# Edge-gather layers: batched record loads, whole-group one-hot construction on the Vector engine, and fewer one-hot and PSUM slots with running-count semaphores

A Trainium2 kernel in raw Bass, reviewed for correctness before it was run.

## The reference

~~~python
import numpy as np
import jax
import jax.numpy as jnp
def _softmax(x, axis=-1):
    return jax.nn.softmax(x, axis=axis)
def _gelu(x):
    return jax.nn.gelu(x, approximate=True)
def _silu(x):
    return jax.nn.silu(x)
def _sigmoid(x):
    return jax.nn.sigmoid(x)
def _layernorm(x, axis=-1, eps=1e-05):
    m = jnp.mean(x, axis=axis, keepdims=True)
    v = jnp.var(x, axis=axis, keepdims=True)
    return (x - m) / jnp.sqrt(v + eps)
def _scatter_add(tgt, idx, src, axis=0):
    return tgt.at[idx].add(src)
def _segment_sum(src, seg, n):
    return jax.ops.segment_sum(src, seg, n)
kernel_name = 'mk_gnn_preln_d4_gnn_r8_d707d7'
def setup_inputs(seed: int=0):
    np.random.seed(seed)
    _w = jnp.asarray
    def _rec_inputs():
        import jax
        import jax.numpy as jnp
        _gk = jax.random.key(seed)
        x = -0.000202 + 1 * jax.random.normal(jax.random.fold_in(_gk, 1), (12500, 64), jnp.float32)
        src = jax.random.randint(jax.random.fold_in(_gk, 2), (400000,), 0, 12500, jnp.int32)
        dst = jnp.minimum((12500 * jax.random.uniform(jax.random.fold_in(_gk, 3), (400000,)) ** 2.0).astype(jnp.int32), 99999)
        _o = jnp.argsort(dst, stable=True)
        src = src[_o]
        dst = dst[_o]
        edge_attr_16 = 0.000312547 + 1.00004 * jax.random.normal(jax.random.fold_in(_gk, 12), (400000, 16), jnp.float32)
        edge_attr_64 = -6.74381e-05 + 0.999835 * jax.random.normal(jax.random.fold_in(_gk, 13), (400000, 64), jnp.float32)
        edge_type_16 = jax.random.randint(jax.random.fold_in(_gk, 15), (400000,), 0, 16, jnp.int32)
        edge_weight1 = jax.random.uniform(jax.random.fold_in(_gk, 16), (400000, 1), jnp.float32, 0.0, 1)
        return (x, src, dst, edge_attr_16, edge_attr_64, edge_type_16, edge_weight1)
    x, src, dst, edge_attr_16, edge_attr_64, edge_type_16, edge_weight1 = _rec_inputs()
    def _L0_gnn_setup():
        import jax, jax.numpy as jnp
        import numpy as np
        N_NODES = 12500
        N_EDGES = 400000
        IN_FEAT = 64
        OUT_FEAT = 64
        NUM_RELS = 16
        key = jax.random.key(seed)
        k1, k2, k3, k4, k5, k6 = jax.random.split(key, 6)
        h = jax.random.normal(k1, (N_NODES, IN_FEAT), dtype=jnp.float32)
        weight = jax.random.normal(k2, (NUM_RELS, IN_FEAT, OUT_FEAT), dtype=jnp.float32) * 0.1
        norm = jax.random.uniform(k3, (N_EDGES, 1), dtype=jnp.float32)
        src = jax.random.randint(k4, (N_EDGES,), 0, N_NODES, dtype=jnp.int32)
        dst = jax.random.randint(k5, (N_EDGES,), 0, N_NODES, dtype=jnp.int32)
        rel_type = jax.random.randint(k6, (N_EDGES,), 0, NUM_RELS, dtype=jnp.int32)
        return {'h': h, 'weight': weight, 'norm': norm, 'src': src, 'dst': dst, 'rel_type': rel_type}
    _L0_gnn_all = _L0_gnn_setup()
    _L0_gnn_in = {k: v for k, v in _L0_gnn_all.items() if k in ('weight',)}
    del _L0_gnn_all
    def _L1_gnn_setup():
        import jax, jax.numpy as jnp
        import numpy as np
        N_NODES = 6250
        N_EDGES = 156250
        D_NODE = 64
        D_EDGE = 64
        M_OUT = 64
        U_OUT = 64
        key = jax.random.key(seed)
        k1, k2, k3, k4, k5, k6 = jax.random.split(key, 6)
        H = jax.random.normal(k1, (N_NODES, D_NODE), dtype=jnp.float32)
        Xe = jax.random.normal(k2, (N_EDGES, D_EDGE), dtype=jnp.float32)
        id_Xe = jax.random.randint(k3, (2, N_EDGES), 0, N_NODES, dtype=jnp.int64)
        M_W = jax.random.normal(k4, (M_OUT, D_NODE + D_EDGE), dtype=jnp.float32) * 0.05
        M_b = jnp.zeros((M_OUT,), dtype=jnp.float32)
        U_W = jax.random.normal(k5, (U_OUT, D_NODE + M_OUT), dtype=jnp.float32) * 0.05
        U_b = jnp.zeros((U_OUT,), dtype=jnp.float32)
        return {'H': H, 'Xe': Xe, 'id_Xe': id_Xe, 'M_W': M_W, 'M_b': M_b, 'U_W': U_W, 'U_b': U_b}
    _L1_gnn_all = _L1_gnn_setup()
    _L1_gnn_in = {k: v for k, v in _L1_gnn_all.items() if k in ('M_W', 'M_b', 'U_W', 'U_b')}
    del _L1_gnn_all
    def _L2_gnn_setup():
        import jax, jax.numpy as jnp
        import numpy as np
        N_NODES = 6250
        N_EDGES = 100000
        D_IN = 64
        D_OUT = 64
        NUM_RELS = 16
        key = jax.random.key(seed)
        k1, k2, k3, k4, k5 = jax.random.split(key, 5)
        feat = jax.random.normal(k1, (N_NODES, D_IN), dtype=jnp.float32)
        weight = jax.random.normal(k2, (NUM_RELS, D_IN, D_OUT), dtype=jnp.float32) * 0.05
        src = jax.random.randint(k3, (N_EDGES,), 0, N_NODES, dtype=jnp.int32)
        dst = jax.random.randint(k4, (N_EDGES,), 0, N_NODES, dtype=jnp.int32)
        etypes = jax.random.randint(k5, (N_EDGES,), 0, NUM_RELS, dtype=jnp.int32)
        return {'feat': feat, 'weight': weight, 'src': src, 'dst': dst, 'etypes': etypes}
    _L2_gnn_all = _L2_gnn_setup()
    _L2_gnn_in = {k: v for k, v in _L2_gnn_all.items() if k in ('weight',)}
    del _L2_gnn_all
    def _L3_gnn_setup():
        import jax, jax.numpy as jnp
        import numpy as np
        N_NODES = 12500
        N_EDGES = 125000
        DIM = 64
        EDGE_DIM = 16
        LN_EPS = 1e-05
        key = jax.random.key(seed)
        ks = jax.random.split(key, 12)
        s = 1.0 / np.sqrt(DIM)
        se = 1.0 / np.sqrt(EDGE_DIM)
        return {'x': jax.random.normal(ks[0], (N_NODES, DIM), dtype=jnp.float32), 'edge_index': jax.random.randint(ks[1], (2, N_EDGES), 0, N_NODES, dtype=jnp.int64), 'edge_attr': jax.random.normal(ks[2], (N_EDGES, EDGE_DIM), dtype=jnp.float32), 'eps': jnp.asarray(0.0, dtype=jnp.float32), 'We': jax.random.uniform(ks[3], (EDGE_DIM, DIM), jnp.float32, -se, se), 'be': jax.random.uniform(ks[4], (DIM,), jnp.float32, -se, se), 'W1': jax.random.uniform(ks[5], (DIM, DIM), jnp.float32, -s, s), 'b1': jax.random.uniform(ks[6], (DIM,), jnp.float32, -s, s), 'W2': jax.random.uniform(ks[7], (DIM, DIM), jnp.float32, -s, s), 'b2': jax.random.uniform(ks[8], (DIM,), jnp.float32, -s, s), 'gamma': jnp.ones((DIM,), dtype=jnp.float32), 'beta': jnp.zeros((DIM,), dtype=jnp.float32)}
    _L3_gnn_all = _L3_gnn_setup()
    _L3_gnn_in = {k: v for k, v in _L3_gnn_all.items() if k in ('eps', 'We', 'be', 'W1', 'b1', 'W2', 'b2', 'gamma', 'beta')}
    del _L3_gnn_all
    return {'x': x, 'src': src, 'dst': dst, 'edge_attr_16': edge_attr_16, 'edge_attr_64': edge_attr_64, 'edge_type_16': edge_type_16, 'edge_weight1': edge_weight1, 'L0_gnn_weight': _L0_gnn_in['weight'], 'L1_gnn_M_W': _L1_gnn_in['M_W'], 'L1_gnn_M_b': _L1_gnn_in['M_b'], 'L1_gnn_U_W': _L1_gnn_in['U_W'], 'L1_gnn_U_b': _L1_gnn_in['U_b'], 'L2_gnn_weight': _L2_gnn_in['weight'], 'L3_gnn_eps': _L3_gnn_in['eps'], 'L3_gnn_We': _L3_gnn_in['We'], 'L3_gnn_be': _L3_gnn_in['be'], 'L3_gnn_W1': _L3_gnn_in['W1'], 'L3_gnn_b1': _L3_gnn_in['b1'], 'L3_gnn_W2': _L3_gnn_in['W2'], 'L3_gnn_b2': _L3_gnn_in['b2'], 'L3_gnn_gamma': _L3_gnn_in['gamma'], 'L3_gnn_beta': _L3_gnn_in['beta']}
def reference(x, src, dst, edge_attr_16, edge_attr_64, edge_type_16, edge_weight1, L0_gnn_weight, L1_gnn_M_W, L1_gnn_M_b, L1_gnn_U_W, L1_gnn_U_b, L2_gnn_weight, L3_gnn_eps, L3_gnn_We, L3_gnn_be, L3_gnn_W1, L3_gnn_b1, L3_gnn_W2, L3_gnn_b2, L3_gnn_gamma, L3_gnn_beta):
    import jax
    import jax.numpy as jnp
    def _L0_gnn_ref(h, weight, norm, src, dst, rel_type):
        import jax, jax.numpy as jnp
        import numpy as np
        N_NODES = 12500
        N_EDGES = 400000
        IN_FEAT = 64
        OUT_FEAT = 64
        NUM_RELS = 16
        n_nodes = h.shape[0]
        transformed = jnp.einsum('nd,rdo->nro', h, weight)
        msg = transformed[src, rel_type] * norm
        agg = jax.ops.segment_sum(msg, dst, num_segments=n_nodes)
        return jax.nn.relu(agg)
    def _L1_gnn_ref(H, Xe, id_Xe, M_W, M_b, U_W, U_b):
        import jax, jax.numpy as jnp
        import numpy as np
        N_NODES = 6250
        N_EDGES = 156250
        D_NODE = 64
        D_EDGE = 64
        M_OUT = 64
        U_OUT = 64
        features = H[id_Xe[0]]
        M_in = jnp.concatenate([features, Xe], axis=1)
        Y = jax.nn.relu(M_in @ M_W.T + M_b)
        Z = jax.ops.segment_sum(Y, id_Xe[1], num_segments=H.shape[0])
        U_in = jnp.concatenate([H, Z], axis=1)
        H_next = jax.nn.relu(U_in @ U_W.T + U_b)
        return H_next
    def _L2_gnn_ref(feat, weight, src, dst, etypes):
        import jax, jax.numpy as jnp
        import numpy as np
        N_NODES = 6250
        N_EDGES = 100000
        D_IN = 64
        D_OUT = 64
        NUM_RELS = 16
        num_rels = weight.shape[0]
        h_src = feat[src]
        msg = jnp.zeros((h_src.shape[0], weight.shape[2]), dtype=feat.dtype)
        for r in range(num_rels):
            mask = etypes == r
            msg = msg + h_src * mask[:, None].astype(feat.dtype) @ weight[r]
        out = jax.ops.segment_sum(msg, dst, num_segments=feat.shape[0])
        return out
    def _L3_gnn_ref(x, edge_index, edge_attr, eps, We, be, W1, b1, W2, b2, gamma, beta):
        import jax, jax.numpy as jnp
        import numpy as np
        N_NODES = 12500
        N_EDGES = 125000
        DIM = 64
        EDGE_DIM = 16
        LN_EPS = 1e-05
        i, j = (edge_index[0], edge_index[1])
        msg = x[j] + (edge_attr @ We + be)
        agg = jax.ops.segment_sum(msg, i, num_segments=x.shape[0])
        h = (1.0 + eps) * x + agg
        out = jax.nn.relu(h @ W1 + b1) @ W2 + b2
        mu = jnp.mean(out, axis=-1, keepdims=True)
        var = jnp.var(out, axis=-1, keepdims=True)
        return (out - mu) * jax.lax.rsqrt(var + LN_EPS) * gamma + beta
    edge_index = jnp.stack([src, dst])
    h = jnp.maximum(_layernorm(x, axis=-1), 0.0)
    x = x + _L0_gnn_ref(h, L0_gnn_weight, edge_weight1, src, dst, edge_type_16)
    h = jnp.maximum(_layernorm(x, axis=-1), 0.0)
    x = x + _L1_gnn_ref(h, edge_attr_64, edge_index, L1_gnn_M_W, L1_gnn_M_b, L1_gnn_U_W, L1_gnn_U_b)
    h = jnp.maximum(_layernorm(x, axis=-1), 0.0)
    x = x + _L2_gnn_ref(h, L2_gnn_weight, src, dst, edge_type_16)
    h = jnp.maximum(_layernorm(x, axis=-1), 0.0)
    x = x + _L3_gnn_ref(h, edge_index, edge_attr_16, L3_gnn_eps, L3_gnn_We, L3_gnn_be, L3_gnn_W1, L3_gnn_b1, L3_gnn_W2, L3_gnn_b2, L3_gnn_gamma, L3_gnn_beta)
    return x
_drawn_inputs = setup_inputs
def setup_inputs(seed=0):
    import zlib
    import numpy as np
    out = dict(_drawn_inputs(seed))
    spreads = {'L1_gnn_M_b': (0.0, 0.1),
     'L1_gnn_U_b': (0.0, 0.293),
     'L3_gnn_gamma': (1.0, 0.2),
     'L3_gnn_beta': (0.0, 0.718)}
    factors = {'L3_gnn_b1': 57.222, 'L3_gnn_b2': 26.544, 'edge_attr_16': 2.86, 'L3_gnn_We': 2.903}
    for name, (base, spread) in spreads.items():
        noise = np.random.default_rng([zlib.crc32(name.encode()), seed]).standard_normal(out[name].shape)
        drawn = base * np.exp(spread * noise) if base else spread * noise
        out[name] = jnp.asarray(drawn.astype(out[name].dtype))
    for name, factor in factors.items():
        out[name] = (out[name] * factor).astype(out[name].dtype)
    return out
~~~

## The kernel before

This version passed the check below.

Parts that the change does not touch are left out, as marked.

~~~python
from contextlib import ExitStack
import concourse.bass as bass
from concourse import mybir
F32 = mybir.dt.float32
BF16 = mybir.dt.bfloat16
I32 = mybir.dt.int32
ALU = mybir.AluOpType
ACT = mybir.ActivationFunctionType
AX = mybir.AxisListType
P = 128
N = 12500
E = 400000
D = 64
R = 16
FE = 16
NB = -(-N // P)
COLS = E // P
G = 8
RING = 4
TILES = -(-((E + NB * (P - 1)) // P) // (G * RING)) * G * RING
GROUPS = TILES // G
SLOTS = TILES * P
NPAD = NB * P
QT = 4
RING2 = 8
QUADS = -(-((E + NB * (QT * P - 1)) // (QT * P)) // (G // QT * RING2)) * (G // QT * RING2)
GROUPS2 = QUADS * QT // G
SLOTS2 = QUADS * QT * P
EPS = 1e-5
ARENA = 53200
R_GIDX, R_SRC, R_SLOT = 0, 1, 2
R_W, R_DSTL = 3, 4
R_ONE, R_EA, R_SRCL = 5, 6, 22
R_Q = 24
RW = 88
MW = D + 1 + FE
PARTS = 3
ROW = PARTS * MW + 1
SKIP = 1 << 20
CG = 5
SG = 5
SIT = COLS // (CG * SG)
RG = 6
RS = 8
AHEAD = 2
KEYS = 2
EQ = 3 * P
EW = EQ + CG * FE
WIDE = KEYS * NB
DV = 86
SPARE = -(-NB // G)
def peeled(engine, count, step):
    step(0)
    with engine.Fori(1, count) as i:
        step(i)
def wait_earlier(engine, semaphore, value):
    if not isinstance(value, int) or value > 0:
        engine.wait_ge(semaphore, value)
class Semaphores:
    def __init__(self, nc):
        self.nc, self.taken = nc, []
    def __call__(self, name):
        self.taken.append(self.nc.alloc_semaphore(name=name))
        return self.taken[-1]
    def end_stage(self):
        self.nc.clear_and_free_semaphores(self.taken)
        self.taken = []
        self.nc.all_engine_barrier()
class Buffers:
    def __init__(self, arena, at=0):
        self.arena, self.at = arena, at
    def take(self, words, dt=F32):
        ap = self.arena[:, self.at:self.at + words]
        self.at += words
        return ap if dt == F32 else ap.bitcast(dt)
def build(nc, a, out):
    ctx = ExitStack()
    with ctx:
        sem = Semaphores(nc)
        rec = nc.dram_tensor("rec", (SLOTS + SPARE * G * P, RW), F32).ap()
        rec2 = nc.dram_tensor("rec2", (SLOTS2, ROW), BF16).ap()
        table = nc.dram_tensor("table", (NPAD, R * D), F32).ap()
        ptable = nc.dram_tensor("ptable", (NPAD, D), F32).ap()
        arena = ctx.enter_context(nc.sbuf_tensor("arena", [P, ARENA], F32))
        consts = Buffers(arena)
        iotaf = consts.take(P)
        ident = consts.take(P)
        iotab = consts.take(P // 2, BF16)
# ... lines 89 to 95 left out
        psum = ctx.enter_context(nc.psum_tensor("psum", [P, 4096], F32))
# ... lines 97 to 129 left out
def starts_stage(nc, sem, a, b, psum, iotaf, ident, iotab, identb, ones, pidx, epsc, blkd, blks,
# ... lines 131 to 146 left out
    FULL = E // (G * P)
    FILLS = (GROUPS - FULL) * G + (GROUPS2 - FULL) * (G // QT)
# ... lines 149 to 153 left out
    TC, QC = ([(c, min(512, n - c)) for c in range(0, n, 512)] for n in (TILES, QUADS))
# ... lines 155 to 161 left out
    with nc.Block() as block:
# ... lines 163 to 180 left out
        @block.gpsimd
        def _(pool):
            nc.gpsimd.iota(iotaf, [[1, P]], base=0, channel_multiplier=0, allow_small_or_imprecise_dtypes=True).then_inc(s_iota, 1)
            nc.gpsimd.iota(pidx, [[0, 1]], base=0, channel_multiplier=1, allow_small_or_imprecise_dtypes=True).then_inc(s_iota, 1)
            nc.gpsimd.iota(nums, [[1, NB + 1]], base=0, channel_multiplier=0, allow_small_or_imprecise_dtypes=True).then_inc(s_iota, 1)
# ... lines 186 to 204 left out
        def _(pe):
            pe.wait_ge(s_cnt, 1)
            nc.tensor.matmul(pre, tri, cnt, start=True, stop=True)
            nc.tensor.matmul(tot, ones, cnt, start=True, stop=True).then_inc(s_pre, 1)
            pe.wait_ge(s_tge, 1)
            for c, w in QC:
                last_quads = nc.tensor.matmul(qps[:, c:c + w], ones, qge[:, c:c + w], start=True, stop=True)
            last_quads.then_inc(s_tps, 1)
            for j, (c, w) in enumerate(TC):
                if j == 0:
                    pe.wait_ge(s_tge, 2)
                if j >= 2:
                    pe.wait_ge(s_blk, j)
                nc.tensor.matmul(tps[j % 2][:, 0:w], ones, tge[:, c:c + w], start=True, stop=True).then_inc(s_tps, 1)
        @block.vector
        def _(dve):
# ... lines 221 to 264 left out
            link(v.tensor_tensor(cnt[:, NB:WIDE], gs[:, 0:NB], gs[:, 1:NB + 1], ALU.subtract))
            v.tensor_scalar(cnt[:, DV:WIDE], cnt[:, DV:WIDE], 0.5, None, ALU.mult).then_inc(s_cnt, 1)
            dve.wait_ge(s_pre, 1)
            quantum = (P, QT * P)
# ... lines 269 to 284 left out
            link(v.tensor_scalar(l2[:, :, 0:1], ti3[:, 0:NB], G.bit_length() - 1, None, ALU.arith_shift_right))
            v.tensor_scalar(l2[:, :, 1:2], ti3[:, 0:NB], G - 1, None, ALU.bitwise_and).then_inc(s_last, 1)
            link(v.tensor_scalar(q2[:, :, 0:1], ti3[:, NB:WIDE], (G // QT).bit_length() - 1, None, ALU.arith_shift_right))
            link(v.tensor_scalar(q2[:, :, 1:2], ti3[:, NB:WIDE], G // QT - 1, None, ALU.bitwise_and))
# ... lines 289 to 291 left out
            for k in range(KEYS):
                link(v.tensor_tensor(wide[:, part[k]], incl[:, part[k]], ident[:, 0:NB], ALU.mult))
                link(v.tensor_reduce(col[k], wide[:, part[k]], AX.X, ALU.add))
            v.tensor_scalar(qge, tio[:, 0:QUADS], col[1], None, ALU.is_ge).then_inc(s_tge, 1)
            v.tensor_scalar(tge, tio, col[0], None, ALU.is_ge).then_inc(s_tge, 1)
            dve.wait_ge(s_tps, 1)
            v.tensor_scalar(blks, qps, -float(1 + P - NB), float(MW), ALU.add, ALU.mult).then_inc(s_blk, 1)
            for j, (c, w) in enumerate(TC):
                dve.wait_ge(s_tps, j + 2)
                v.tensor_scalar(blkd[:, c:c + w], tps[j % 2][:, 0:w], -float(1 + P - NB), float(D),
                                ALU.add, ALU.mult).then_inc(s_blk, 1)
            dve.wait_ge(s_blk, len(TC) + 1)
def record_stage(nc, sem, a, b, psum, iotaf, ident, identb, epsc, ints, flts, srcl, keys, off, padq, lasts, x, rec, rec2, table):
# ... lines 305 to 338 left out
    TAKES = 3
    with nc.Block() as block:
        @block.sync
        def _(sp):
# ... lines 343 to 346 left out
            for k in range(CG):
                sp.dma_start(biasq[:, k * D:(k + 1) * D], a["mb"].to_broadcast([P, D])).then_inc(s_w, 16)
            def load(i, g):
                wait_earlier(sp, s_q[g], i)
# ... lines 351 to 451 left out
        def _(act):
            act.wait_ge(s_const, 1)
            def step(i, block=True):
                for g in range(SG):
# ... lines 456 to 462 left out
                    nc.scalar.copy(r[:, :, R_SRCL:R_SRCL + 1], srcl[:, bass.ds(c, CG)].rearrange("p (j o) -> p j o", o=1))
                    act.wait_ge(s_ld[g], i * 16 + 16)
                    nc.scalar.copy(r[:, :, R_EA:R_EA + FE], edge[g][:, EQ:EW].rearrange("p (j f) -> p j f", f=FE)).then_inc(s_av[g], 1)
                    if g == 3 and block:
# ... lines 467 to 469 left out
            step(0, block=False)
            act.wait_ge(s_sum, 1)
            nc.scalar.activation(small[2], small[1], ACT.Sqrt, bias=epsc, scale=1.0 / D).then_inc(s_std, 1)
            act.wait_ge(s_v, LN_LINKS + 1)
# ... lines 474 to 479 left out
        def _(dve):
# ... lines 481 to 486 left out
            def one_hots(m, g):
                keyw = keys[:, bass.ds(m * (CG * KEYS), CG * KEYS)].rearrange("p (t o) -> p t o", o=1).to_broadcast([P, CG * KEYS, NB])
                v.tensor_tensor(buf[g].rearrange("p (t w) -> p t w", w=NB), numsw, keyw, ALU.is_equal).then_inc(s_hot, 1)
            def take(m, g, n):
                dve.wait_ge(s_run, m * TAKES + n + 1)
# ... lines 492 to 494 left out
                v.tensor_tensor(prod[g][:, 2 * n * WIDE:2 * n * WIDE + w], run[:, 0:w], buf[g][:, 2 * n * WIDE:2 * n * WIDE + w],
                                ALU.mult).then_inc(s_sel, 1)
            def reduce(m, g):
                dve.wait_ge(s_sel, m * TAKES + TAKES)
                v.tensor_reduce(posf[:, g * CG * KEYS:(g + 1) * CG * KEYS], prod[g].rearrange("p (t w) -> p t w", w=NB),
                                AX.X, ALU.add).then_inc(s_red, 1)
            ORDERS = 6
            def order(i):
# ... lines 503 to 507 left out
                dve.wait_ge(s_ord, i * ORDERS + 3)
                v.tensor_scalar(addr, addr, 0x7FFFFC00, None, ALU.bitwise_and).then_inc(s_ord, 1)
                dve.wait_ge(s_ord, i * ORDERS + 4)
                v.tensor_tensor(addr, addr, lane, ALU.bitwise_or).then_inc(s_ord, 1)
                dve.wait_ge(s_ord, i * ORDERS + 5)
                v.tensor_tensor(addr, addr, low, ALU.bitwise_or).then_inc(s_ord, 1)
                dve.wait_ge(s_ord, i * ORDERS + 6)
            def step(i, block=True, ranks=True, ahead=True):
                for g in range(SG):
                    m = (i + 1) * SG + g
# ... lines 518 to 529 left out
                    v.tensor_tensor(r[:, :, R_Q:RW], psq[g % 2].rearrange("p (j f) -> p j f", f=D),
                                    biasq.rearrange("p (j f) -> p j f", f=D), ALU.add).then_inc(s_qv[g], 1)
                    if ranks:
                        take(m, g, 2)
# ... lines 534 to 554 left out
            for g in range(SG):
                last = v.memset(recs[g], 1.0)
            last.then_inc(s_const, 1)
            v.memset(x, 0.0).then_inc(s_z, 1)
            dve.wait_ge(s_const, 1)
            dve.wait_ge(s_w, 16 * (2 + CG))
            step(0, block=False)
# ... lines 562 to 570 left out
        @block.gpsimd
        def _(pool):
            def step(i):
                for g in range(SG):
                    pool.wait_ge(s_av[g], i + 1)
                    pool.wait_ge(s_qv[g], i + 1)
                    pool.sem_inc(s_begun)
                    for j in range(CG):
                        nc.gpsimd.indirect_dma_start(rec, bass.IndirectOffsetOnAxis(ap=stage[g][:, j:j + 1], axis=0),
                                                     recs[g][:, j * RW:(j + 1) * RW], None).then_inc(s_sc[g], 16)
            peeled(pool, SIT, step)
            for g in range(SG):
                pool.wait_ge(s_sc[g], SIT * 16 * CG)
            pool.wait_ge(s_out, NB * 16)
LN_LINKS = 6
def layer_norm(nc, dve, link, s_sum, s_std, n, src, xc, sq, small, relu, blocks=NB):
    v = nc.vector
    s3 = src.rearrange("p (b f) -> p b f", f=D)
# ... lines 589 to 594 left out
    link(v.tensor_tensor(sq, xc, xc, ALU.mult))
    v.tensor_reduce(var, q3, AX.X, ALU.add).then_inc(s_sum, 1)
    dve.wait_ge(s_std, n)
    link(v.reciprocal(rs, rs))
    if relu:
        link(v.scalar_tensor_tensor(c3, c3, 0.0, wide(rs), ALU.max, ALU.mult))
    else:
        link(v.tensor_tensor(c3, c3, wide(rs), ALU.mult))
def tables_stage(nc, sem, a, name, b, psum, identb, epsc, x, acc, h, how, weight, dest, hparts):
    width = weight.shape[1] if weight is not None else 0
    sq = b.take(NB * D)
# ... lines 606 to 618 left out
    with nc.Block() as block:
# ... lines 620 to 633 left out
        @block.gpsimd
        def _(pool):
            if width:
                pool.wait_ge(s_h, 1)
                def step(i):
                    for k in range(2):
                        wait_earlier(pool, s_t[k], i)
                        pool.sem_inc(s_begun)
                        at = i * (2 * PARTS * D) + k * PARTS * D
# ... lines 643 to 646 left out
        def _(act):
            act.wait_ge(s_sum, 1)
            nc.scalar.activation(small[2], small[1], ACT.Sqrt, bias=epsc, scale=1.0 / D).then_inc(s_std, 1)
            if width:
                def step(i):
                    for k in range(2):
                        act.wait_ge(s_mm[k], i + 1)
                        wait_earlier(act, s_out[k], i * 16)
                        nc.scalar.copy(tb[k][:, 0:half], ps_m[k][:, 0:half]).then_inc(s_ca[k], 1)
                peeled(act, NB // 2, step)
        @block.tensor
        def _(pe):
# ... lines 659 to 663 left out
            def products(i, k):
# ... lines 665 to 669 left out
                for n, (left, right) in enumerate(pairs):
                    for c in range(0, width, half):
                        last = nc.tensor.matmul(ps_m[k][:, c:c + half], left, right[:, c:c + half], start=n == 0, stop=n == len(pairs) - 1)
                last.then_inc(s_mm[k], 1)
            if width:
                pe.wait_ge(s_wp, 2)
# ... lines 676 to 685 left out
        def _(dve):
            v = nc.vector
            chain = [0]
            def link(ins):
                chain[0] += 1
                ins.then_inc(s_v, 1)
                dve.wait_ge(s_v, chain[0])
            if width:
                dve.wait_ge(s_w, 32)
                link(v.tensor_copy(wparts[0], w))
                link(v.tensor_tensor(wrest, w, wparts[0], ALU.subtract))
                link(v.tensor_copy(wparts[1], wrest))
                link(v.tensor_tensor(wparts[2], wrest, wparts[1], ALU.subtract))
                v.tensor_copy(wmixed[0:D, :], wparts[0][0:D, :]).then_inc(s_wp, 1)
                v.tensor_copy(wmixed[D:P, :], wparts[1][D:P, :]).then_inc(s_wp, 1)
            if how == "relu":
                link(v.scalar_tensor_tensor(x, acc, 0.0, x, ALU.max, ALU.add))
            elif how == "add":
                link(v.tensor_tensor(x, x, acc, ALU.add))
            layer_norm(nc, dve, link, s_sum, s_std, 1, x, h, sq, small, True)
            h3, rest = h.rearrange("p (b f) -> p b f", f=D), sq.rearrange("p (b f) -> p b f", f=D)
            p4 = hparts.rearrange("p (b k f) -> p b k f", k=PARTS, f=D)
            link(v.tensor_copy(p4[:, :, 0, :], h3))
            link(v.tensor_tensor(rest, h3, p4[:, :, 0, :], ALU.subtract))
            link(v.tensor_copy(p4[:, :, 1, :], rest))
            link(v.tensor_tensor(p4[:, :, 2, :], rest, p4[:, :, 1, :], ALU.subtract))
            v.sem_inc(s_h)
            def copy_turned(i, k):
                dve.wait_ge(s_t[k], i + 1)
                wait_earlier(dve, s_mm[k], i)
                v.tensor_copy(ht[k], ps_t[k]).then_inc(s_tc[k], 1)
            def copy_product(i, k):
                if width > 512:
                    dve.wait_ge(s_mm[k], i + 1)
                    wait_earlier(dve, s_out[k], i * 16)
                    v.tensor_copy(tb[k][:, half:width], ps_m[k][:, half:width]).then_inc(s_cv[k], 1)
            if width:
                def step(i, more=True):
                    copy_turned(i, 1)
                    copy_product(i, 0)
                    if more:
                        copy_turned(i + 1, 0)
                    copy_product(i, 1)
                copy_turned(0, 0)
                peeled(dve, last_pair, step)
                step(last_pair, False)
def gather_layer(nc, sem, name, b, psum, iotaf, blkd, acc, rec, table, field, weighted, relu_q):
    recs, rows, hot = ([b.take(G * n) for _ in range(RG)] for n in (RW, D, P))
    s_ld, s_g, s_hot, s_mm, s_sum, s_msg = ([sem(f"{name}_{n}{q}") for q in range(RG)] for n in ("ld", "g", "hot", "mm", "sum", "msg"))
    s_add = [sem(f"{name}_add{j}") for j in range(G)]
    s_zero, s_begun = sem(f"{name}_zero"), sem(f"{name}_begun")
    recg = rec.rearrange("(g p j) w -> g p (j w)", p=P, j=G)
    tab = table if table.shape[1] == D else table.rearrange("n (r f) -> (n r) f", f=D)
    ps = [psum[:, 512 * q:512 * (q + 1)] for q in range(RG)]
    TURNS, REST = GROUPS // RG, GROUPS % RG
    with nc.Block() as block:
        @block.sync
        def _(sp):
            def step(i, groups=RG):
                for q in range(groups):
                    wait_earlier(sp, s_g[q], i * (16 * G))
                    wait_earlier(sp, s_hot[q], i)
                    if relu_q:
                        wait_earlier(sp, s_sum[q], i)
                    sp.dma_start(recs[q], recg[bass.ds(i * RG + q, 1)].rearrange("o p w -> (o p) w")).then_inc(s_ld[q], 16)
            peeled(sp, TURNS, step)
            step(TURNS, REST)
        @block.gpsimd
        def _(pool):
            def step(i, groups=RG):
                for q in range(groups):
                    idx = recs[q].bitcast(I32).rearrange("p (j w) -> p j w", w=RW)
                    pool.wait_ge(s_ld[q], i * 16 + 16)
                    wait_earlier(pool, s_mm[q], i)
                    pool.sem_inc(s_begun)
                    for j in range(G):
                        nc.gpsimd.indirect_dma_start(rows[q][:, j * D:(j + 1) * D], None, tab,
                                                     bass.IndirectOffsetOnAxis(ap=idx[:, j, field:field + 1], axis=0)).then_inc(s_g[q], 16)
            peeled(pool, TURNS, step)
            step(TURNS, REST)
        @block.vector
        def _(dve):
            v = nc.vector
            regs = [dve.alloc_register(f"{name}_at{j}") for j in range(G)]
            v.memset(acc, 0.0).then_inc(s_zero, 1)
            dve.wait_ge(s_zero, 1)
            def one_hots(i, q):
                r = recs[q].rearrange("p (j w) -> p j w", w=RW)
                dve.wait_ge(s_ld[q], i * 16 + 16)
                wait_earlier(dve, s_mm[q], i)
                for j in range(G):
                    last = v.tensor_scalar(hot[q][:, j * P:(j + 1) * P], iotaf, r[:, j, R_DSTL:R_DSTL + 1],
                                           r[:, j, R_W:R_W + 1] if weighted else None,
                                           ALU.is_equal, *([ALU.mult] if weighted else []))
                last.then_inc(s_hot[q], 1)
            def add_group(i, q):
                dve.load(regs, blkd[0:1, bass.ds(i * (RG * G) + q * G, G)])
                ats = [dve.snap(reg, min_val=0, max_val=(NB - 1) * D) for reg in regs]
                dve.wait_ge(s_mm[q], i + 1)
                n = i * RG + q
                if not isinstance(n, int):
                    n = dve.snap(n, min_val=1, max_val=GROUPS)
                for j in range(G):
                    block_sum = acc[:, bass.ds(ats[j], D)]
                    if j == 0:
                        wait_earlier(dve, s_add[G - 1], n)
                    elif j == 1:
                        n1 = n + 1
                        if not isinstance(n1, int):
                            n1 = dve.snap(n1, min_val=1, max_val=GROUPS)
                        dve.wait_ge(s_add[0], n1)
                    else:
                        dve.wait_ge(s_add[j - 1], n1)
                    v.tensor_tensor(block_sum, block_sum, ps[q][:, j * D:(j + 1) * D], ALU.add).then_inc(s_add[j], 1)
            def add_terms(i, q):
                r = recs[q].rearrange("p (j w) -> p j w", w=RW)
                mine = rows[q].rearrange("p (j f) -> p j f", f=D)
                dve.wait_ge(s_g[q], i * (16 * G) + 16 * G)
                v.tensor_tensor(mine, mine, r[:, :, R_Q:RW], ALU.add).then_inc(s_sum[q], 1)
            def step(i, groups=RG, ahead=True):
                for q in range(groups):
                    if ahead:
                        one_hots(i + (q + AHEAD) // RG, (q + AHEAD) % RG)
                    if relu_q:
                        add_terms(i, q)
                    if q:
                        add_group(i, q - 1)
                    elif not isinstance(i, int) or i:
                        add_group(i - 1, RG - 1)
            for q in range(AHEAD):
                one_hots(0, q)
            peeled(dve, TURNS, step)
            step(TURNS, REST, ahead=False)
            add_group(TURNS, REST - 1)
        @block.scalar
        def _(act):
            if relu_q:
                def step(i, groups=RG):
                    for q in range(groups):
                        act.wait_ge(s_sum[q], i + 1)
                        nc.scalar.activation(rows[q], rows[q], ACT.Relu).then_inc(s_msg[q], 1)
                peeled(act, TURNS, step)
                step(TURNS, REST)
        @block.tensor
        def _(pe):
            def step(i, groups=RG):
                for q in range(groups):
                    pe.wait_ge(s_hot[q], i + 1)
                    if relu_q:
                        pe.wait_ge(s_msg[q], i + 1)
                    else:
                        pe.wait_ge(s_g[q], i * (16 * G) + 16 * G)
                    wait_earlier(pe, s_add[G - 1], (i - 1) * RG + (q + 1))
                    for j in range(G):
                        last = nc.tensor.matmul(ps[q][:, j * D:(j + 1) * D], hot[q][:, j * P:(j + 1) * P],
                                                rows[q][:, j * D:(j + 1) * D], start=True, stop=True)
                    last.then_inc(s_mm[q], 1)
            peeled(pe, TURNS, step)
            step(TURNS, REST)
def update_stage(nc, sem, a, b, psum, ident, x, acc, h):
    uw, ub = b.take(D), b.take(D)
    cat, ct = ([b.take(P) for _ in range(2)] for _ in range(2))
    pos = [b.take(D) for _ in range(2)]
    s_w, s_cat, s_t, s_ct, s_mm, s_b, s_x = (sem(f"u_{n}") for n in ("w", "cat", "t", "ct", "mm", "b", "x"))
    ps_t = [psum[:, 512 * k:512 * k + P] for k in range(2)]
    ps_m = [psum[:, 1024 + 512 * k:1024 + 512 * k + D] for k in range(2)]
    with nc.Block() as block:
        @block.sync
        def _(sp):
            sp.dma_start(uw, a["uw"]).then_inc(s_w, 16)
            sp.dma_start(ub, a["ub"].to_broadcast([P, D])).then_inc(s_w, 16)
        @block.scalar
        def _(act):
            def step(i):
                for k in range(2):
                    wait_earlier(act, s_t, i * 2 + k)
                    nc.scalar.copy(cat[k][:, 0:D], h[:, bass.ds(i * (2 * D) + k * D, D)])
                    nc.scalar.copy(cat[k][:, D:P], acc[:, bass.ds(i * (2 * D) + k * D, D)]).then_inc(s_cat, 1)
                    act.wait_ge(s_t, i * 2 + (k + 1))
                    wait_earlier(act, s_mm, i * 2 + k)
                    nc.scalar.copy(ct[k], ps_t[k]).then_inc(s_ct, 1)
            peeled(act, NB // 2, step)
        @block.tensor
        def _(pe):
            pe.wait_ge(s_w, 32)
            def step(i):
                for k in range(2):
                    pe.wait_ge(s_cat, i * 2 + (k + 1))
                    nc.tensor.transpose(ps_t[k], cat[k], ident).then_inc(s_t, 1)
                    pe.wait_ge(s_ct, i * 2 + (k + 1))
                    wait_earlier(pe, s_b, i * 2 + k)
                    nc.tensor.matmul(ps_m[k], ct[k], uw, start=True, stop=True).then_inc(s_mm, 1)
            peeled(pe, NB // 2, step)
        @block.vector
        def _(dve):
            v = nc.vector
            dve.wait_ge(s_w, 32)
            def step(i):
                for k in range(2):
                    xb = x[:, bass.ds(i * (2 * D) + k * D, D)]
                    dve.wait_ge(s_mm, i * 2 + (k + 1))
                    wait_earlier(dve, s_x, i * 2 + k)
                    v.tensor_tensor(pos[k], ps_m[k], ub, ALU.add).then_inc(s_b, 1)
                    dve.wait_ge(s_b, i * 2 + (k + 1))
                    v.scalar_tensor_tensor(xb, pos[k], 0.0, xb, ALU.max, ALU.add).then_inc(s_x, 1)
            peeled(dve, NB // 2, step)
def scatter_messages(nc, sem, b, psum, iotaf, identb, blkd, hparts, spare, rec, rec2):
    HW = PARTS * D
    TERM = 1 + FE
# ... lines 895 to 907 left out
    TURNS, REST = GROUPS // RS, GROUPS % RS
# ... lines 909 to 912 left out
    with nc.Block() as block:
        @block.sync
        def _(sp):
            def step(i, groups=RS):
                for q in range(groups):
                    wait_earlier(sp, s_sc[q], i * (16 * G))
                    sp.dma_start(recs[q], recg[bass.ds(i * RS + q, 1)].rearrange("o p w -> (o p) w")).then_inc(s_ld[q], 16)
            peeled(sp, TURNS, step)
            step(TURNS, REST)
        @block.gpsimd
        def _(pool):
            def step(i, groups=RS):
                for q in range(groups):
                    idx = recs[q].bitcast(I32).rearrange("p (j w) -> p j w", w=RW)
                    pool.wait_ge(s_r, i * RS + (q + 1))
                    pool.wait_ge(s_f, i * RS + (q + 1))
                    pool.sem_inc(s_begun)
                    for j in range(G):
                        nc.gpsimd.indirect_dma_start(rec2, bass.IndirectOffsetOnAxis(ap=idx[:, j, R_SLOT:R_SLOT + 1], axis=0),
                                                     rows[q][:, j * ROW:(j + 1) * ROW], None,
                                                     bounds_check=SLOTS2 - 1, oob_is_err=False).then_inc(s_sc[q], 16)
            peeled(pool, TURNS, step)
            step(TURNS, REST)
            for q in range(RS):
                pool.wait_ge(s_sc[q], (TURNS + (q < REST)) * 16 * G)
        @block.vector
        def _(dve):
            v = nc.vector
            v.tensor_copy(iotap, iotaf).then_inc(s_const, 1)
            dve.wait_ge(s_const, 1)
            def one_hots(i, q):
                r = recs[q].rearrange("p (j w) -> p j w", w=RW)
                terms = r[:, :, R_ONE:R_ONE + TERM]
                dve.wait_ge(s_ld[q], i * 16 + 16)
                v.tensor_tensor(hot[q].rearrange("p (j w) -> p j w", w=P), iotas,
                                r[:, :, R_DSTL:R_DSTL + 1].to_broadcast([P, G, P]), ALU.is_equal).then_inc(s_hot, 1)
                v.tensor_tensor(leftj[q], terms, upper(recs[q], RW)[:, :, R_ONE:R_ONE + TERM], ALU.subtract).then_inc(s_left, 1)
                dve.wait_ge(s_left, i * RS + (q + 1))
                v.tensor_tensor(rowj[q][:, :, D:MW], leftj[q], upper(left[q], TERM), ALU.subtract)
            def take_group(i, q):
                dve.wait_ge(s_mm, i * RS + (q + 1))
                v.tensor_copy(rowj[q][:, :, 0:PARTS * MW].rearrange("p j (k w) -> p j k w", w=MW)[:, :, :, 0:D],
                              ps_m.rearrange("p (j k f) -> p j k f", k=4, f=D)[:, :, 0:PARTS, :]).then_inc(s_r, 1)
            def step(i, groups=RS):
                for q in range(groups):
                    if groups == RS or q + AHEAD < groups:
# ... lines 959 to 965 left out
        def _(act):
            def step(i, groups=RS):
                for q in range(groups):
                    n = i * RS + q
                    act.wait_ge(s_ld[q], i * 16 + 16)
                    nc.scalar.copy(rowj[q][:, :, 2 * MW + D:ROW], upper(recs[q], RW)[:, :, R_ONE:R_SRCL + 1])
                    act.wait_ge(s_left, n + 1)
                    nc.scalar.copy(rowj[q][:, :, MW + D:2 * MW], upper(left[q], TERM)).then_inc(s_f, 1)
                    act.wait_ge(s_t, n + 1)
                    wait_earlier(act, s_mm, n - 1)
                    nc.scalar.copy(hot_t[q % 2], ps_t[q % 2]).then_inc(s_tc, 1)
            peeled(act, TURNS, step)
            step(TURNS, REST)
        @block.tensor
        def _(pe):
            regs = [pe.alloc_register(f"m_in{j}") for j in range(G)]
            def turn(i, q):
                n = i * RS + q
                pe.wait_ge(s_hot, n + 1)
                wait_earlier(pe, s_tc, n - 1)
                for j in range(G):
                    last = nc.tensor.transpose(ps_t[q % 2][:, j * P:(j + 1) * P], hot[q][:, j * P:(j + 1) * P], identb)
                last.then_inc(s_t, 1)
            def take(i, q):
# ... lines 990 to 994 left out
                for j in range(G):
                    last = nc.tensor.matmul(ps_m[:, j * 256:j * 256 + HW], hot_t[q % 2][:, j * P:(j + 1) * P],
                                            hparts[:, bass.ds(ats[j] * PARTS, HW)], start=True, stop=True)
                last.then_inc(s_mm, 1)
            def step(i, groups=RS):
                for q in range(groups):
                    if groups == RS or q + 1 < groups:
# ... lines 1002 to 1006 left out
def source_sums(nc, sem, b, psum, iotab, blks, acc2, rec2):
# ... lines 1008 to 1012 left out
    GQ = G // QT
    ps = [[psum[:, 512 * (GQ * q + u):512 * (GQ * q + u) + MW] for u in range(GQ)] for q in range(RING)]
    with nc.Block() as block:
        @block.sync
        def _(sp):
            def step(i):
                for q in range(RING2):
                    wait_earlier(sp, s_mm[q], i)
                    sp.dma_start(rows[q], rec2g[bass.ds(i * RING2 + q, 1)].rearrange("o p w -> (o p) w")).then_inc(s_ld[q], 16)
            peeled(sp, GROUPS2 // RING2, step)
        @block.vector
        def _(dve):
            v = nc.vector
            regs = [dve.alloc_register(f"c_at{j}") for j in range(RING2 * GQ)]
            v.memset(acc2, 0.0).then_inc(s_add, 1)
            def add_group(i, q):
                if q == 0:
                    dve.load(regs, blks[0:1, bass.ds(i * (RING2 * GQ), RING2 * GQ)])
                ats = [dve.snap(regs[q * GQ + u], min_val=0, max_val=(NB - 1) * MW) for u in range(GQ)]
                dve.wait_ge(s_mm[q], i + 1)
                for u in range(GQ):
                    block_sum = acc2[:, bass.ds(ats[u], MW)]
                    dve.wait_ge(s_add, i * (RING2 * GQ) + (q * GQ + u + 1))
                    v.tensor_tensor(block_sum, block_sum, ps[q % RING][u], ALU.add).then_inc(s_add, 1)
            def step(i):
                for q in range(RING2):
                    dve.wait_ge(s_place[q], i + 1)
                    wait_earlier(dve, s_mm[q], i)
                    for j in range(G):
                        last = v.tensor_scalar(hot[q][:, j * P:(j + 1) * P], iotab, place[q][:, j:j + 1], None, ALU.is_equal)
                    last.then_inc(s_hot[q], 1)
                    if q >= 2:
                        add_group(i, q - 2)
# ... lines 1046 to 1051 left out
        def _(act):
            def step(i):
                for q in range(RING2):
                    act.wait_ge(s_ld[q], i * 16 + 16)
                    wait_earlier(act, s_hot[q], i)
                    nc.scalar.copy(place[q].rearrange("p (j o) -> p j o", o=1),
                                   rows[q].rearrange("p (j w) -> p j w", w=ROW)[:, :, ROW - 1:ROW]).then_inc(s_place[q], 1)
            peeled(act, GROUPS2 // RING2, step)
        @block.tensor
        def _(pe):
            def step(i):
                for q in range(RING2):
                    pe.wait_ge(s_hot[q], i + 1)
                    wait_earlier(pe, s_add, i * (RING2 * GQ) + ((q - RING + 1) * GQ + 1))
                    for j in range(G):
                        for k in range(PARTS):
                            at = j * ROW + k * MW
                            last = nc.tensor.matmul(ps[q % RING][j // QT], hot[q][:, j * P:(j + 1) * P], rows[q][:, at:at + MW],
                                                    start=j % QT == 0 and k == 0, stop=j % QT == QT - 1 and k == PARTS - 1)
                    last.then_inc(s_mm[q], 1)
            peeled(pe, GROUPS2 // RING2, step)
def last_stage(nc, sem, a, b, psum, ident, epsc, x, acc, h, acc2, out):
# ... lines 1074 to 1076 left out
    BL = 7
# ... lines 1078 to 1085 left out
    with nc.Block() as block:
        @block.sync
        def _(sp):
# ... lines 1089 to 1094 left out
            for t, n in ((b2, "b2"), (gam, "gamma"), (bet, "beta")):
                sp.dma_start(t, a[n].to_broadcast([P, D])).then_inc(s_w, 16)
            sp.dma_start(ep, a["eps"].to_broadcast([P, 1])).then_inc(s_w, 16)
            sp.wait_ge(s_x, 1)
            sp.dma_start(out[0:whole * P, :].rearrange("(b p) f -> p b f", p=P), x3[:, 0:whole, :]).then_inc(s_out, 16)
# ... lines 1100 to 1102 left out
        def _(dve):
# ... lines 1104 to 1116 left out
            def step(i):
# ... lines 1118 to 1120 left out
                v.scalar_tensor_tensor(mb.rearrange("p (b f) -> p b f", f=D), h3[:, at, :], ep, a3[:, at, 0:D],
                                       ALU.mult, ALU.add).then_inc(s_m, 1)
                dve.wait_ge(s_a, i + 1)
                wait_earlier(dve, s_u, i)
# ... lines 1125 to 1127 left out
                dve.wait_ge(s_o, i + 1)
                v.tensor_tensor(o3[:, at, :], ps_o[:, 0:BL * D].rearrange("p (b f) -> p b f", f=D), bias, ALU.add).then_inc(s_ob, 1)
            peeled(dve, steps, step)
            dve.wait_ge(s_ob, steps)
# ... lines 1132 to 1134 left out
            link(v.tensor_tensor(h3, h3, wide(bet), ALU.add))
            v.tensor_tensor(x, x, h, ALU.add).then_inc(s_x, 1)
        @block.scalar
        def _(act):
# ... lines 1139 to 1182 left out
def kernel(x, src, dst, edge_attr_16, edge_attr_64, edge_type_16, edge_weight1, L0_gnn_weight, L1_gnn_M_W,
# ... lines 1184 to 1211 left out
    for name, value in arrays.items():
        value = np.ascontiguousarray(value)
        in_map["in_" + name] = value
        aps[name] = nc.dram_tensor("in_" + name, value.shape, mybir.dt.from_np(value.dtype), kind="ExternalInput").ap()
    result = nc.dram_tensor("result", (N, D), F32, kind="ExternalOutput").ap()
# ... lines 1217 to 1220 left out
~~~

## The change

The change makes the edge-gather layers cheaper per group. Records for four groups now arrive in one DMA, and the ring of gathered rows deepens from six groups to twelve. One-hot matrices are built for all eight tiles of a group with one or two broadcast tensor operations, reading the lane numbers from a PSUM copy. Five rotating one-hot buffers and PSUM banks hold the work between Vector and Tensor engines, and single counters `s_mm` and `s_msg` replace the per-slot semaphores.

~~~diff
--- before.py
+++ after.py
@@ -39,9 +39,11 @@
 SKIP = 1 << 20
 CG = 5
 SG = 5
 SIT = COLS // (CG * SG)
-RG = 6
+RG = 12
+LG = 4
+SB = 5
 RS = 8
 AHEAD = 2
 KEYS = 2
 EQ = 3 * P
@@ -729,35 +731,42 @@
                 copy_turned(0, 0)
                 peeled(dve, last_pair, step)
                 step(last_pair, False)
 def gather_layer(nc, sem, name, b, psum, iotaf, blkd, acc, rec, table, field, weighted, relu_q):
-    recs, rows, hot = ([b.take(G * n) for _ in range(RG)] for n in (RW, D, P))
-    s_ld, s_g, s_hot, s_mm, s_sum, s_msg = ([sem(f"{name}_{n}{q}") for q in range(RG)] for n in ("ld", "g", "hot", "mm", "sum", "msg"))
+    loads = [b.take(LG * G * RW) for _ in range(RG // LG)]
+    recs = [loads[q // LG][:, q % LG * G * RW:(q % LG + 1) * G * RW] for q in range(RG)]
+    rows = [b.take(G * D) for _ in range(RG)]
+    hot = [b.take(G * P) for _ in range(SB)]
+    assert b.at <= ARENA - NB * D
+    s_ld = [sem(f"{name}_ld{k}") for k in range(RG // LG)]
+    s_g, s_hot, s_sum = ([sem(f"{name}_{n}{q}") for q in range(RG)] for n in ("g", "hot", "sum"))
     s_add = [sem(f"{name}_add{j}") for j in range(G)]
-    s_zero, s_begun = sem(f"{name}_zero"), sem(f"{name}_begun")
-    recg = rec.rearrange("(g p j) w -> g p (j w)", p=P, j=G)
+    s_const, s_begun, s_is, s_mm, s_msg = (sem(f"{name}_{n}") for n in ("const", "begun", "is", "mm", "msg"))
+    recg = rec.rearrange("(g p j) w -> p g (j w)", p=P, j=G)
     tab = table if table.shape[1] == D else table.rearrange("n (r f) -> (n r) f", f=D)
-    ps = [psum[:, 512 * q:512 * (q + 1)] for q in range(RG)]
+    ps = [psum[:, 512 * k:512 * (k + 1)] for k in range(SB)]
+    iotap = psum[:, 512 * SB:512 * SB + P]
+    iotas = iotap.rearrange("p (o w) -> p o w", o=1).to_broadcast([P, G, P])
+    same = psum[:, 512 * (SB + 1):512 * (SB + 1) + G * P]
     TURNS, REST = GROUPS // RG, GROUPS % RG
     with nc.Block() as block:
         @block.sync
         def _(sp):
             def step(i, groups=RG):
-                for q in range(groups):
-                    wait_earlier(sp, s_g[q], i * (16 * G))
-                    wait_earlier(sp, s_hot[q], i)
-                    if relu_q:
-                        wait_earlier(sp, s_sum[q], i)
-                    sp.dma_start(recs[q], recg[bass.ds(i * RG + q, 1)].rearrange("o p w -> (o p) w")).then_inc(s_ld[q], 16)
+                for k in range(groups // LG):
+                    for q in range(k * LG, (k + 1) * LG):
+                        wait_earlier(sp, s_g[q], i * (16 * G))
+                    wait_earlier(sp, s_sum[q] if relu_q else s_hot[q], i)
+                    sp.dma_start(loads[k].rearrange("p (g w) -> p g w", g=LG), recg[:, bass.ds(i * RG + k * LG, LG), :]).then_inc(s_ld[k], 16)
             peeled(sp, TURNS, step)
             step(TURNS, REST)
         @block.gpsimd
         def _(pool):
             def step(i, groups=RG):
                 for q in range(groups):
                     idx = recs[q].bitcast(I32).rearrange("p (j w) -> p j w", w=RW)
-                    pool.wait_ge(s_ld[q], i * 16 + 16)
-                    wait_earlier(pool, s_mm[q], i)
+                    pool.wait_ge(s_ld[q // LG], i * 16 + 16)
+                    wait_earlier(pool, s_mm, (i - 1) * RG + (q + 1))
                     pool.sem_inc(s_begun)
                     for j in range(G):
                         nc.gpsimd.indirect_dma_start(rows[q][:, j * D:(j + 1) * D], None, tab,
                                                      bass.IndirectOffsetOnAxis(ap=idx[:, j, field:field + 1], axis=0)).then_inc(s_g[q], 16)
@@ -766,24 +775,31 @@
         @block.vector
         def _(dve):
             v = nc.vector
             regs = [dve.alloc_register(f"{name}_at{j}") for j in range(G)]
-            v.memset(acc, 0.0).then_inc(s_zero, 1)
-            dve.wait_ge(s_zero, 1)
+            v.tensor_copy(iotap, iotaf).then_inc(s_const, 1)
+            v.memset(acc, 0.0).then_inc(s_const, 1)
+            dve.wait_ge(s_const, 2)
             def one_hots(i, q):
+                n = i * RG + q
                 r = recs[q].rearrange("p (j w) -> p j w", w=RW)
-                dve.wait_ge(s_ld[q], i * 16 + 16)
-                wait_earlier(dve, s_mm[q], i)
-                for j in range(G):
-                    last = v.tensor_scalar(hot[q][:, j * P:(j + 1) * P], iotaf, r[:, j, R_DSTL:R_DSTL + 1],
-                                           r[:, j, R_W:R_W + 1] if weighted else None,
-                                           ALU.is_equal, *([ALU.mult] if weighted else []))
-                last.then_inc(s_hot[q], 1)
+                lanes = r[:, :, R_DSTL:R_DSTL + 1].to_broadcast([P, G, P])
+                ones = hot[q % SB].rearrange("p (j w) -> p j w", w=P)
+                dve.wait_ge(s_ld[q // LG], i * 16 + 16)
+                wait_earlier(dve, s_mm, n - (SB - 1))
+                if weighted:
+                    wait_earlier(dve, s_hot[(q - 1) % RG], i + min(q, 1))
+                    same3 = same.rearrange("p (j w) -> p j w", w=P)
+                    v.tensor_tensor(same3, iotas, lanes, ALU.is_equal).then_inc(s_is, 1)
+                    dve.wait_ge(s_is, n + 1)
+                    v.tensor_tensor(ones, same3, r[:, :, R_W:R_W + 1].to_broadcast([P, G, P]), ALU.mult).then_inc(s_hot[q], 1)
+                else:
+                    v.tensor_tensor(ones, iotas, lanes, ALU.is_equal).then_inc(s_hot[q], 1)
             def add_group(i, q):
                 dve.load(regs, blkd[0:1, bass.ds(i * (RG * G) + q * G, G)])
                 ats = [dve.snap(reg, min_val=0, max_val=(NB - 1) * D) for reg in regs]
-                dve.wait_ge(s_mm[q], i + 1)
                 n = i * RG + q
+                dve.wait_ge(s_mm, n + 1)
                 if not isinstance(n, int):
                     n = dve.snap(n, min_val=1, max_val=GROUPS)
                 for j in range(G):
                     block_sum = acc[:, bass.ds(ats[j], D)]
@@ -795,17 +811,17 @@
                             n1 = dve.snap(n1, min_val=1, max_val=GROUPS)
                         dve.wait_ge(s_add[0], n1)
                     else:
                         dve.wait_ge(s_add[j - 1], n1)
-                    v.tensor_tensor(block_sum, block_sum, ps[q][:, j * D:(j + 1) * D], ALU.add).then_inc(s_add[j], 1)
+                    v.tensor_tensor(block_sum, block_sum, ps[q % SB][:, j * D:(j + 1) * D], ALU.add).then_inc(s_add[j], 1)
             def add_terms(i, q):
                 r = recs[q].rearrange("p (j w) -> p j w", w=RW)
                 mine = rows[q].rearrange("p (j f) -> p j f", f=D)
                 dve.wait_ge(s_g[q], i * (16 * G) + 16 * G)
                 v.tensor_tensor(mine, mine, r[:, :, R_Q:RW], ALU.add).then_inc(s_sum[q], 1)
-            def step(i, groups=RG, ahead=True):
+            def step(i, groups=RG):
                 for q in range(groups):
-                    if ahead:
+                    if groups == RG or q + AHEAD < groups:
                         one_hots(i + (q + AHEAD) // RG, (q + AHEAD) % RG)
                     if relu_q:
                         add_terms(i, q)
                     if q:
@@ -814,33 +830,34 @@
                         add_group(i - 1, RG - 1)
             for q in range(AHEAD):
                 one_hots(0, q)
             peeled(dve, TURNS, step)
-            step(TURNS, REST, ahead=False)
+            step(TURNS, REST)
             add_group(TURNS, REST - 1)
         @block.scalar
         def _(act):
             if relu_q:
                 def step(i, groups=RG):
                     for q in range(groups):
                         act.wait_ge(s_sum[q], i + 1)
-                        nc.scalar.activation(rows[q], rows[q], ACT.Relu).then_inc(s_msg[q], 1)
+                        nc.scalar.activation(rows[q], rows[q], ACT.Relu).then_inc(s_msg, 1)
                 peeled(act, TURNS, step)
                 step(TURNS, REST)
         @block.tensor
         def _(pe):
             def step(i, groups=RG):
                 for q in range(groups):
+                    n = i * RG + q
                     pe.wait_ge(s_hot[q], i + 1)
                     if relu_q:
-                        pe.wait_ge(s_msg[q], i + 1)
+                        pe.wait_ge(s_msg, n + 1)
                     else:
                         pe.wait_ge(s_g[q], i * (16 * G) + 16 * G)
-                    wait_earlier(pe, s_add[G - 1], (i - 1) * RG + (q + 1))
+                    wait_earlier(pe, s_add[G - 1], n - (SB - 1))
                     for j in range(G):
-                        last = nc.tensor.matmul(ps[q][:, j * D:(j + 1) * D], hot[q][:, j * P:(j + 1) * P],
+                        last = nc.tensor.matmul(ps[q % SB][:, j * D:(j + 1) * D], hot[q % SB][:, j * P:(j + 1) * P],
                                                 rows[q][:, j * D:(j + 1) * D], start=True, stop=True)
-                    last.then_inc(s_mm[q], 1)
+                    last.then_inc(s_mm, 1)
             peeled(pe, TURNS, step)
             step(TURNS, REST)
 def update_stage(nc, sem, a, b, psum, ident, x, acc, h):
     uw, ub = b.take(D), b.take(D)
~~~

## The check

The check is the build for the chip, then a run in the instruction-level simulator with its race detector on. The run must end, and the outputs must be finite and agree with the reference within bounds. The ways it can end:

A. it passes
B. a data race: two accesses to the same memory (SBUF, PSUM or DRAM) that nothing orders, a PSUM bank conflict among them
C. a semaphore race: a wait that different increments can meet, or an increment or clear that is not ordered with a wait and can change what the wait sees
D. deadlock or hang: instructions wait on each other for ever, whether the build finds the cycle, the simulator stops, or the run times out
E. NaN or inf turns up in an output or on the way
F. wrong values: finite, but they differ from the reference by more than the check allows
G. a read of memory that was never written or still holds another tile's data, or an access out of bounds
H. the build refuses the kernel: no space, an operand or instruction that the hardware rules do not allow, or a check of the builder such as low-precision accumulation
I. the chip stops the program with an error

## The review, before the run

**Trip counts.** `GROUPS` is 3232/8 = 404. With `RG = 12`, `TURNS` is 33 and `REST` is 8. The remainder step issues 8 // 4 = 2 loads, and its last slice is groups 400 to 403, within range. The loop's last trip builds one-hots 0 and 1 of the remainder. `q + AHEAD < groups` covers 2 to 7.

**Record buffers.** SP overwrites `loads[k]` after `s_g` of all four groups, so the index reads are done. It also waits on `s_sum` or `s_hot` of the last group. The Vector engine completes in order, so that covers the three earlier groups and, in the relu case, the one-hots that precede `add_terms`. Safe. `s_ld[k]` has one DMA in flight, because the next load waits for every consumer of the present one.

**Gathered rows.** `wait_earlier(pool, s_mm, (i - 1) * RG + (q + 1))` means group n-12 has been multiplied. `rows[q]` has 12 slots indexed by q, so the wait matches the reuse. Safe.

**`same` and `iotap`.** `same` is rewritten after `s_hot[(q - 1) % RG]` reaches `i + min(q, 1)`, which is the preceding group's multiply. The `s_is` wait orders write and read. `iotap` is covered by `s_const` at 2. Banks 0–4, 5 and 6–7 are disjoint. Each tensor_tensor takes only one PSUM input.

**One-hot slots: least trust.** The slot is `hot[q % SB]`, while the wait is `wait_earlier(dve, s_mm, n - (SB - 1))`, written for a ring indexed by n % 5. `RG` is 12 and `SB` is 5, so the two rotations disagree at each trip boundary. The slots for q = 7 to 11 are 2, 3, 4, 0, 1, and the next trip starts again at 0, 1.

- Group 10 uses slot 0, and group 12 (i = 1, q = 0) uses slot 0 again.
- Before writing group 12, the Vector engine waits for `s_mm >= 8`, which proves groups 0 to 7 finished.
- Program order adds little. `one_hots(1, 0)` is issued in step q = 10, after `add_group(0, 8)`, which waited for `s_mm >= 9`.
- Group 10's matmuls are therefore not known to be done. They wait for `s_hot[10]`, `s_g[10]` and `s_add[G - 1] >= 6`, none of which relates to the write for group 12.

In the layer without `relu_q`, the Vector write and the Tensor read of `hot[0]` are unordered. Groups 11 and 13 collide the same way on slot 1, and it recurs at each of the 33 trip boundaries.

With `relu_q`, `one_hots(n + 2)` precedes `add_terms(n)`, and matmul n waits for that sum through `s_msg`. There group 10 is ordered after the overwrite and always uses group 12's one-hots, giving wrong sums.

**PSUM banks.** `ps[q % SB]` has the same rotation. Matmul 12 waits for `s_add[G - 1] >= 8`, so only adds 0 to 7 are proved. Its `s_hot[0]` wait extends that to add 8. Bank 0 still belongs to group 10, whose `add_group(0, 10)` is issued in step q = 11, after the one-hots of 12. The Tensor write and the Vector read of bank 0 are unordered in both layer kinds. The Trainium skill, "PSUM — Partial Sum Buffer", says such a same-bank meeting is not arbitrated: it raises a collision error and can return wrong data.

The earlier version indexed hot buffers and banks by q with `RG` slots, so reuse distance and waits agreed.

**Deadlock.** Matmul n needs add n-5, which needs matmul n-5. One-hots run two groups ahead and their loads need only earlier trips' consumers. No cycle.

**Space.** The stage takes 8448 + 6144 + 5120 = 19712 words, against 13440 before, guarded by an assert. The arena's starting offset is not shown, so a small risk of refusal remains. Semaphores number 52 for this layer, under the 256 on the core, of which some are reserved.

**Numerics and shapes.** fp32 equality and one multiply match the earlier arithmetic. The load's [128, 4, 704] shapes agree on both sides. No record outside the earlier range is read.

The unordered pair occurs at the first trip boundary, so the race detector should report it before outputs are compared.

Chances: A 3%, B 86%, C 2%, D 1%, E 1%, F 4%, G 1%, H 2%, I 0%.

Forecast: B

## The result

The version failed with a data race.

~~~text
RaceCondition: Single-core race (core 0)
READ(arena) without proper synchronization with prior op WRITE(arena) which is DVE instruction #6834, but this READ is only synchronized with DVE instructions through #6814.
Prior Instruction I-4411 : DVE TensorTensor wait:S[g0_is]>=13 out=[dt.float32@arena_set+41170:[[53200, 128], [1, 1024]]] in=[dt.float32@psum_set+3072:[[4096, 128], [1, 1024]], dt.float32@arena_set+26581:[[53200, 128], [88, 8], [0, 128]]] op=AluOpType.mult  update:S[g0_hot0]++1
Current Instruction I-6667 :  PE Matmult wait:S[g0_add7]>=6 out=[dt.float32@psum_set:[[4096, 128], [1, 64]]] in=[dt.float32@arena_set+40146:[[53200, 128], [1, 64]], dt.float32@arena_set+41170:[[53200, 128], [1, 128]]] start_tensor_calc=True stop_tensor_calc=True tile_size=(128, 128) tile_position=(0, 0) 
~~~

## The repair

A later version passed the same check. Against the failing version:

~~~diff
--- before.py
+++ after.py
@@ -36,19 +36,19 @@
 MW = D + 1 + FE
 PARTS = 3
 ROW = PARTS * MW + 1
 SKIP = 1 << 20
 CG = 5
 SG = 5
 SIT = COLS // (CG * SG)
 RG = 12
 LG = 4
-SB = 5
+SB = 4
 RS = 8
 AHEAD = 2
 KEYS = 2
 EQ = 3 * P
 EW = EQ + CG * FE
 WIDE = KEYS * NB
 DV = 86
 SPARE = -(-NB // G)
 def peeled(engine, count, step):
~~~

## Why

**The fault.** Two rotations disagree. Buffers are picked by slot, `hot[q % SB]` and `ps[q % SB]`, where q restarts at 0 each trip. The waits that guard reuse count groups, `n = i * RG + q`: `wait_earlier(dve, s_mm, n - (SB - 1))` and `wait_earlier(pe, s_add[G - 1], n - (SB - 1))`. By themselves they cover the reuse only if any previous user of group n's buffer is group n-5 or an earlier one. With `RG = 12` and `SB = 5`, q = 10 and 11 use slots 0 and 1, and the next trip starts at slots 0 and 1 again. The reuse distance there is 2.

**The message, decoded.**
- The PE read waits for `S[g0_add7]>=6`. `n - (SB - 1)` is 6 for n = 10, so this is group 10.
- The prior write waits for `S[g0_is]>=13`, which is `n + 1` for n = 12. It updates `g0_hot0`, so it is q = 0 of trip 1.
- The record operand starts at 26581. Subtracting `R_W` = 3 puts `loads[0]` at 26578.
- The loads take 8448 words, so `rows[0]` is at 35026, `rows[10]` at 40146 and `hot[0]` at 41170. Both matmul operands match.

**The order of events.** `one_hots(1, 0)` is issued in step q = 10 of trip 0. Its wait, `s_mm >= 8`, proves groups 0 to 7. `add_group(0, 8)`, earlier in program order, waited for `s_mm >= 9`. Nothing ahead of the write waits for group 10's matmuls, so the Vector engine may overwrite `hot[0]` first.

From group 10's multiply to group 12's the Vector engine issues 8 adds, 2 one-hot operations, 8 adds and 2 more, which is 20. The gap from #6814 to #6834 is 20. If only these tensor operations are numbered, #6814 is group 10's own multiply, which the PE knows through `s_hot[10]`.

**The repair.** The only changed line is `SB = 4`. Twelve is a multiple of four, so `q % SB` equals `n % SB` in every trip; the remainder starts at group 396, also a multiple of four. The waits become n-3, which proves groups 0 to n-4, and n-4 is now the previous user of the slot for every n from 4 on. The same holds for the banks and `s_add[G - 1]`. This cures the fault in both resources; it does not merely silence the check.

The line also moves `iotap` to bank 4 and `same` to banks 5 and 6, and saves 1024 words. Those effects are not part of the cure. `SB = 6` also divides 12, but `same` would need words 3584 to 4607 of a 4096-word PSUM, and the `g0` stage would end at 47314 against the assert's 46928 (not run).

**Not settled.** The run reports one pair. The PSUM clash between matmul 12 and `add_group(0, 10)` on bank 0 in the layer without `relu_q`, and the wrong sums with `relu_q`, follow from the code but no run shows them. What held group 10's matmuls back is not shown either.

## On a chip

Yes: the engines run independently, so by the code the Vector engine can replace `hot[0]` before group 10's matmuls read it, and those sums would then use group 12's one-hots. In the layer without `relu_q`, the unordered use of bank 0 could also raise a collision error and corrupt data, by the Trainium skill's "PSUM — Partial Sum Buffer". No chip run is shown.

## The review in hindsight

The review was right, and it named the very pair that the tool reported: group 12's write and group 10's read of `hot[0]`, in the layer without `relu_q`. The deciding step was to compare the two indexings, "The slot is `hot[q % SB]`, while the wait is `wait_earlier(dve, s_mm, n - (SB - 1))`", and then to write out the slots on both sides of the trip boundary.

It then looked for any other ordering, found that program order reaches only `s_mm >= 9`, and checked that none of the waits of group 10's matmuls bears on the overwrite. That turned a suspicion into a forecast. The message bears out the numbers: `S[g0_add7]>=6` is the value it gave for group 10.

It left the arena's starting offset open. The message now gives 26578 for the `g0` layer, so that stage ends at 46290, below the assert's 46928.

One claim of the review is too wide: that the bank 0 accesses are unordered "in both layer kinds". With `relu_q`, matmul 12 waits for `s_msg >= 13`, hence for `add_terms(1, 0)`, which the Vector engine issues after `add_group(0, 10)`. The bank 0 pair is therefore ordered there and is a race in the layer without `relu_q` alone. The forecast does not rest on this claim.

## What to carry to other kernels

When a ring is indexed by a loop-local slot modulo its size but guarded by a running count, check that the trip length is a multiple of the ring size. Compare the reuse distance with the wait in either case; if it is not a multiple, write out the last slots of one trip and the first of the next to find that distance. Do this for every resource that shares the modulus, SBUF buffers and PSUM banks alike, whenever a change separates ring size from trip length.
